# A change to a kernel

A Trainium2 kernel in raw Bass. Each change is traced through the code before it is run; then its result is given, and at the end why.

## The inputs

From the reference program:

~~~python
kernel_name = 'mk_prb_d1_jaxref_r4_551a56'
~~~

The reference program's inputs, by name, type and shape:

~~~text
L0_attn_x: float32 [8, 1024, 512]
L0_attn_Wq: float32 [256, 512]
L0_attn_Wk: float32 [256, 512]
L0_attn_Wv: float32 [512, 512]
L0_attn_Wog: float32 [512, 512]
L0_attn_Wig: float32 [8, 512]
L0_attn_big: float32 [8]
L0_attn_Wfg: float32 [8, 512]
L0_attn_bfg: float32 [8]
L0_attn_gamma: float32 [8, 64]
L0_attn_Wout: float32 [512, 512]
L0_ffn_w_gate: float32 [2048, 512]
L0_ffn_w_up: float32 [2048, 512]
L0_ffn_w_down: float32 [512, 2048]
~~~

## The kernel

This version passes the check below. Parts that the changes do not touch are left out, as marked.

~~~python
from contextlib import ExitStack
import concourse.bass as bass
from concourse import mybir
ALU = mybir.AluOpType
ACT = mybir.ActivationFunctionType
AX = mybir.AxisListType
F32 = mybir.dt.float32
F32R = mybir.dt.float32r
F16 = mybir.dt.float16
BF16 = mybir.dt.bfloat16
I32 = mybir.dt.int32
P = 128
D = 512
KC = D // P
BATCH, SEQ = 8, 1024
BLOCK = 256
NCH = BLOCK // P
NB = BATCH * SEQ // BLOCK
PER_SEQ = SEQ // BLOCK
NH, DQ, DV = 8, 32, 64
NG = 2
HG = NH // NG
assert HG == KC
VW = DV + 2
GW = HG * VW
HID = 2048
NJ = HID // P
GR = 40
G_LOW = 64
NU = 2 * NH * DQ
XS = 2.0 ** 8
WS = 2.0 ** 14
HS = 2.0 ** -50
OS = 2.0 ** 10
QKS = 2.0 ** 5
CAP = 15.0
LN_EPS, EPS = 1e-5, 1e-6
USES = (["gates", "q", "k", "v0", "v1", "ffn0", "ffn1", "ffn2", "ffn3", "wT", "ffn4", "wbc", "kT", "ffn5", "o0",
         "ffn6", "st0", "ffn7", "ffn8", "st1", "ffn9", "ffn10", "st2", "ffn11", "hoT0", "ffn12", "st3", "o1",
         "ffn13", "att0", "ffn14", "ffn15", "hoT1", "xT0", "xT1", "att1"])
NUSE = len(USES)
assert NUSE % 3 == 0
def bank_no(name):
    return USES.index(name) % 3
def uses_of(b, before=NUSE):
    return len(USES[b:before:3])
AFTER = {j: [] for j in range(NJ)}
# ... lines 48 to 54 left out
AFTER[8] = ["es2", "pv1", "center0"]
AFTER[9] = ["scale0", "xn1"]
AFTER[10] = ["heads0", "es3", "pv2"]
AFTER[11] = ["hoT0"]
AFTER[12] = ["pv3", "o1", "center1"]
AFTER[13] = ["att0", "scale1"]
AFTER[14] = ["heads1"]
AFTER[15] = ["hoT1", "xT0", "xT1"]
UNIT_IN = {j + 1: int(step[-1]) for j in AFTER for step in AFTER[j] if step.startswith("pv")}
SLOT = 2048
GCOLS = KC * GR
SLOTS = {"qk": 0, "v": 1, "o": 2, "out": 3, "g": 4, "u": 8, "d": 12}
PARTS = {"gates": 1, "qk": 1, "v": 1, "o": 1, "out": 1, "g": 4, "u": 4, "d": 4}
WNAMES = list(PARTS)
NS = len(WNAMES)
NSLOT = 16
GROUPS = [["gates", "qk", "v"], ["g"], ["u"], ["d"], ["o"], ["out"]]
POOL_LOW = [("qk", 0), ("v", 0), ("g", 0), ("g", 2), ("u", 0)]
PE_LOW = [("g", 1), ("g", 3), ("u", 1)]
def pieces(names):
    return [(n, k) for n in names for k in range(PARTS[n])]
ORDER = pieces(n for names in GROUPS for n in names)
NPIECES = len(ORDER)
def low_done(piece):
    before = ORDER[:ORDER.index(piece) + 1]
    for own in (POOL_LOW, PE_LOW):
        if piece in own:
            return len([p_ for p_ in before if p_ in own])
    return len([p_ for p_ in before if p_ not in POOL_LOW and p_ not in PE_LOW])
START = 1
DVE_OWN = 58
class Count:
    def __init__(self, sem, per):
        self.sem, self.per, self.k = sem, per, 0
    def step(self, ins):
        self.k += 1
        ins.then_inc(self.sem, 1)
    def settle(self, eng, i):
        eng.wait_ge(self.sem, i * self.per + self.k)
    def close(self):
        assert self.k == self.per, (self.k, self.per)
def mlstm_mlp_kernel(nc, x, w_dram, gate_bias, gamma, out):
    ctx = ExitStack()
    with ctx:
        def sb(name, shape, dt):
            return ctx.enter_context(nc.sbuf_tensor(name, shape, dt))
        def pb(name):
            return ctx.enter_context(nc.psum_tensor(name, [P, 512], F32))
        def sem(name):
            return ctx.enter_context(nc.semaphore(name))
        slots = sb("weights", [P, NSLOT, 2, SLOT], F16)
        w_gates = sb("parts_gates", [P, KC, P], F16)
        def in_slot(name):
            return slots[:, SLOTS[name], :, :]
# ... lines 109 to 112 left out
        w_g = slots[:, SLOTS["g"]:SLOTS["g"] + KC, :, :]
        w_u = slots[:, SLOTS["u"]:SLOTS["u"] + KC, :, :]
        w_d = slots[:, SLOTS["d"]:SLOTS["d"] + 4, :, :].rearrange("p s h (j f) -> p s h j f", j=4)
        ident = sb("ident", [P, P], F32)
        spread = sb("spread", [P, NG, P], F32R)
        diag = sb("diag", [P, NH], F32)
        own_head = sb("own_head", [P, GW], F32)
        restart = sb("restart", [NH, BLOCK], F32)
        keep = sb("keep", [P, NB + 1], F32)
        ones = sb("ones", [NH, P], F32)
        amax = sb("amax", [P, NPIECES], F32)
        amax_own = sb("amax_own", [P, NS], F32)
        amax_row = sb("amax_row", [NH, NS], F32)
        amax_diag = sb("amax_diag", [NH, NS], F32)
        amax_all = sb("amax_all", [P, NS], F32)
        amax_out = sb("amax_out", [P, KC], F32)
        out_scale = sb("out_scale", [P, KC], F32)
        minus_one = sb("minus_one", [P, P], F16)
        scale_diag = {n: sb(f"scale_{n}", [P, P], F32) for n in ("g", "u")}
        pow2 = sb("pow2", [P, NS], F32)
        wscale = sb("wscale", [P, NS], F32)
        unscale = sb("unscale", [P, NS + 4], F32)
        bias = sb("bias", [GR, 1], F32)
        gam = sb("gam", [P, KC], F32)
        half_pow = sb("half_pow", [P, NH], F32)
        begun = sb("begun", [1, 16], F32)
        ln_eps = sb("ln_eps", [P, NCH], F32)
        xs = sb("xs", [P, NCH], F32)
        minus_xs = sb("minus_xs", [P, NCH], F32)
        sc = {n: i for i, n in enumerate(WNAMES)}
        xt = sb("xt", [P, KC, 2, BLOCK], F16)
        we_r = sb("we_r", [GR, BLOCK], F32R)
        pair_r = sb("pair_r", [P, NH, P], F16)
        pair_l = sb("pair_l", [P, BLOCK], F16)
        sizes = [("qs", 512), ("qi", 512), ("kf", 512), ("kt", 512),
                 ("v", NCH * NH * VW), ("to", 512), ("pm", 1024), ("lf", 256), ("ip", 256), ("bc", 256),
                 ("mm", 256), ("upd", GW), ("num", NH * VW),
# ... lines 150 to 161 left out
        def in_arena(n):
            return arena[:, n * SLOT:(n + 1) * SLOT]
        def as_f32(n):
            return slots[:, n, :, :].rearrange("p h n -> p (h n)").bitcast(F32)
# ... lines 166 to 197 left out
        HB = 3
# ... lines 199 to 216 left out
        w_max_all = sem("w_max_all")
        w_diag = sem("w_diag")
        w_low_full = sem("w_low_full")
        w_split_act = sem("w_split_act")
# ... lines 221 to 228 left out
        pool_set = sem("pool_set")
        ready_set = sem("ready_set")
        first_xt = sem("first_xt")
        x_loaded = sem("x_loaded")
# ... lines 233 to 258 left out
        num_ready = sem("num_ready")
        state_ready = sem("state_ready")
        centered = sem("centered")
        squared = sem("squared")
# ... lines 263 to 274 left out
        def high(name, k):
            return w_gates[:, :, 0:GR] if name == "gates" else slots[:, SLOTS[name] + k, 0, :]
        def low(name, k):
            return w_gates[:, :, G_LOW:G_LOW + GR] if name == "gates" else slots[:, SLOTS[name] + k, 1, :]
        def staged(name, k):
            w = stage[name, k]
            return w.rearrange("p (k f) -> p k f", k=KC) if name == "gates" else w
        def wait_split(eng, name, k):
            n = low_done((name, k))
            if (name, k) in POOL_LOW:
                eng.wait_ge(w_split_pool, n)
            elif (name, k) in PE_LOW:
                eng.wait_ge(w_split_act, n)
            else:
                eng.wait_ge(w_split, n)
        low_banks = (*work, o_bank)
        def bank(name):
            return work[bank_no(name)]
        def free_of(name):
            return work_free[bank_no(name)]
        def wait_bank(eng, i, name):
            n, b = USES.index(name), bank_no(name)
            eng.wait_ge(work_free[b], START + i * uses_of(b) + uses_of(b, n))
        def wait_full(eng, i, name):
            eng.wait_ge(work_full, i * NUSE + USES.index(name) + 1)
        def wait_drained(eng, i, name):
            b = bank_no(name)
            eng.wait_ge(work_free[b], START + i * uses_of(b) + uses_of(b, USES.index(name)) + 1)
        block = ctx.enter_context(nc.Block())
        x_blocks = x.rearrange("(i c p) d -> i p c d", c=NCH, p=P)
        out_blocks = out.rearrange("(i c p) d -> i p c d", c=NCH, p=P)
        @block.sync
        def _(sp):
# ... lines 308 to 310 left out
            for n, k in ORDER:
                if (n, k) == ("d", 3):
                    wait_split(sp, "qk", 0)
                if n == "out":
                    wait_split(sp, "v", 0)
                step = GCOLS if n == "gates" else SLOT
                sp.dma_start(stage[n, k], w_dram[n][:, k * step:(k + 1) * step]).then_inc(w_loaded[n, k], 16)
            with sp.Fori(0, NB) as i:
                sp.wait_ge(res_copied, NCH * (i + 1))
                sp.dma_start(xin, x_blocks[bass.ds((i + 1) % NB, 1), :, :, :]).then_inc(x_loaded, 16)
                sp.wait_ge(res_done, START + NCH * (i + 1))
                sp.dma_start(out_blocks[bass.ds(i, 1), :, :, :], res).then_inc(out_stored, 16)
            sp.wait_ge(x_loaded, 16 * (NB + 1))
            sp.wait_ge(out_stored, START + 16 * NB)
        @block.gpsimd
        def _(pool):
            g = nc.gpsimd
            own_k = [0]
            def link(ins):
                own_k[0] += 1
                ins.then_inc(pool_set, 1)
                pool.wait_ge(pool_set, own_k[0])
            def norm_factors(i, own):
                own.step(g.tensor_tensor(rstd, mean_var[:, :, 1], ln_eps[:, :], ALU.add))
                own.settle(pool, i)
                own.step(g.tensor_tensor(rstd, rstd, half_pow[:, 0:NCH], ALU.pow))
                own.settle(pool, i)
                own.step(g.tensor_tensor(shift, rstd, minus_xs[:, :], ALU.mult))
                own.settle(pool, i)
                own.step(g.tensor_tensor(rstd, rstd, xs[:, :], ALU.mult))
                g.tensor_tensor(shift, shift, mean_var[:, :, 0], ALU.mult).then_inc(factors_ready, 1)
            link(g.memset(ident[:, :], 0.0))
            link(g.affine_select(out=ident[:, :], in_=ident[:, :], compare_op=ALU.not_equal, fill=1.0, base=0,
                                 pattern=[[-1, P]], channel_multiplier=1))
            link(g.memset(ones[:, :], 1.0))
# ... lines 346 to 368 left out
            def pool_low(n, k):
                pool.wait_ge(w_hi, ORDER.index((n, k)) + 1)
                g.tensor_tensor(low(n, k), staged(n, k), high(n, k), ALU.subtract).then_inc(w_split_pool, 1)
# ... lines 372 to 394 left out
            for n, started in enumerate((*work_free, out_stored, res_done, exp_done, p_ready, num_ready, ho_ready,
                                         state_ready)):
                g.memset(begun[0:1, n:n + 1], 0.0).then_inc(started, START)
            wait_split(pool, "out", 0)
            link(g.memset(v[:, :, :, DV:DV + 1], 1.0))
            g.memset(v[:, :, :, DV + 1:VW], 0.0).then_inc(ready_set, 1)
            pool.wait_ge(ready_set, 1)
            with pool.Fori(0, NB) as i:
                own = Count(pool_own, 8)
                def pair(c):
                    g.tensor_tensor(pair_r[0:GR, :, :],
                                    uhl[0:GR, c * P:(c + 1) * P].unsqueeze(1).broadcast_to((GR, NH, P)),
                                    diag[0:GR, :].unsqueeze(2).broadcast_to((GR, NH, P)),
                                    ALU.mult).then_inc(pair_ready, 1)
                pool.wait_ge(parts_ready, i + 1)
                pair(0)
                for j in range(NJ):
# ... lines 412 to 414 left out
                    for step in AFTER[j]:
                        if step.startswith("es"):
                            k = int(step[-1])
                            pool.wait_ge(exp_done, START + i * 4 + k + 1)
                            own.step(g.tensor_tensor(begun[0:1, 15:16], half_pow[0:1, 0:1], half_pow[0:1, 1:2],
                                                     ALU.add))
# ... lines 421 to 434 left out
        def _(act):
            s = nc.scalar
            def high_part(n, k):
                if n == "u":
                    wait_split(act, "g", k)
                elif n == "d":
                    wait_split(act, "u", k)
                elif n == "out":
                    wait_split(act, "o", 0)
                w, scale = staged(n, k), wscale[:, sc[n]:sc[n] + 1]
                if (n, k) in POOL_LOW:
                    s.activation(w, w, ACT.Copy, scale=scale).then_inc(w_in_place, 1)
                    act.wait_ge(w_in_place, low_done((n, k)))
                    s.activation(high(n, k), w, ACT.Copy).then_inc(w_hi, 1)
                elif n == "out":
                    for c in range(KC):
                        part = slice(c * D, (c + 1) * D)
                        s.activation(high(n, k)[:, part], w[:, part], ACT.Copy,
                                     scale=out_scale[:, c:c + 1]).then_inc(w_hi, 1)
                else:
                    s.activation(high(n, k), w, ACT.Copy, scale=scale).then_inc(w_hi, 1)
            def low_from_pe(n, k):
                act.wait_ge(w_low_full, low_done((n, k)))
                for c in range(KC):
                    ins = s.activation(low(n, k)[:, c * D:(c + 1) * D], low_banks[c][:, :], ACT.Copy)
                ins.then_inc(w_split_act, 1)
            def x_high(i, c, src):
                s.activation(xt[:, :, 0, c * P:(c + 1) * P], src.rearrange("p (k t) -> p k t", k=KC),
                             ACT.Copy).then_inc(xt_hi, 1)
            def norm_x(i, c):
                act.wait_ge(factors_ready, i + 1)
                s.activation(xn[:, c, :], xin[:, c, :], ACT.Identity, bias=shift[:, c:c + 1],
                             scale=rstd[:, c:c + 1]).then_inc(xn_ready, 1)
            for c in range(NCH):
                norm_x(0, c)
                act.wait_ge(first_xt, c + 1)
                x_high(0, c, (e_bank, s_bank)[c][:, :])
            for r, names in enumerate(GROUPS):
                act.wait_ge(w_scaled, r + 2 if names == ["out"] else r + 1)
                for n, k in pieces(names):
                    high_part(n, k)
                    if (n, k) == ("g", 2):
                        low_from_pe("g", 1)
                    elif (n, k) == ("u", 0):
                        low_from_pe("g", 3)
                    elif (n, k) == ("u", 2):
                        low_from_pe("u", 1)
            act.wait_ge(w_unscaled, 1)
            act.wait_ge(ready_set, 1)
            with act.Fori(0, NB) as i:
                own = Count(act_own, 2)
                wait_full(act, i, "gates")
                s.activation(lf[0:GR, :], bank("gates")[G_LOW:G_LOW + GR, 0:BLOCK], ACT.Copy).then_inc(gates_low, 1)
                wait_drained(act, i, "gates")
                own.step(s.activation(tg[0:GR, :], lf[0:GR, :], ACT.Tanh, bias=bias[:, 0:1],
                                      scale=unscale[0:GR, 0:1]))
                own.settle(act, i)
                own.step(s.activation(lf[0:NH, :], tg[32:32 + NH, :], ACT.Exp, scale=-CAP))
                own.settle(act, i)
                s.activation(lf[0:NH, :], lf[0:NH, :], ACT.Ln, bias=1.0).then_inc(log_f_ready, 1)
                wait_full(act, i, "q")
                s.activation(at["qs"], bank("q")[:, :], ACT.Copy,
                             scale=unscale[:, NS:NS + 1]).then_inc(free_of("q"), 1)
                wait_full(act, i, "k")
                s.activation(at["kf"], bank("k")[:, :], ACT.Copy,
                             scale=unscale[:, sc["qk"]:sc["qk"] + 1]).then_inc(free_of("k"), 1)
                wait_drained(act, i, "k")
                s.activation(qp[:, 0, :, :], qs, ACT.Copy, scale=unscale[:, NS + 2:NS + 3]).then_inc(qk_hi, 1)
                s.activation(kp[:, 0, :, :], kf, ACT.Copy, scale=unscale[:, NS + 2:NS + 3]).then_inc(qk_hi, 1)
                for c in range(NCH):
                    wait_full(act, i, f"v{c}")
                    s.activation(v[:, c, :, 0:DV], bank(f"v{c}")[:, :].rearrange("p (h e) -> p h e", h=NH), ACT.Copy,
                                 scale=unscale[:, sc["v"]:sc["v"] + 1]).then_inc(free_of(f"v{c}"), 1)
                act.wait_ge(out_stored, START + 16 * i)
                act.wait_ge(x_loaded, 16 * (i + 1))
                for c in range(NCH):
                    s.activation(res[:, c, :], xin[:, c, :], ACT.Copy).then_inc(res_copied, 1)
                for j in range(NJ):
# ... lines 513 to 515 left out
                    s.activation(tt[:, j % 2, :], bank(f"ffn{j}")[:, 0:BLOCK], ACT.Tanh,
                                 scale=unscale[:, sc["g"]:sc["g"] + 1]).then_inc(tanh_done, 1)
                    wait_drained(act, i, f"ffn{j}")
                    s.activation(hh[:, j % HB, 0, :], tt[:, j % 2, :], ACT.Copy).then_inc(h_hi, 1)
# ... lines 520 to 522 left out
                    for step in AFTER[j]:
                        k = int(step[-1]) if step[-1].isdigit() else 0
                        if step == "wT":
                            wait_full(act, i, "wT")
# ... lines 527 to 532 left out
                        elif step in ("o0", "o1"):
                            wait_full(act, i, step)
                            act.wait_ge(ho_ready, START + i * NCH + k)
                            s.activation(to, bank(step)[:, :], ACT.Tanh,
                                         scale=unscale[:, sc["o"]:sc["o"] + 1]).then_inc(free_of(step), 1)
                        elif step.startswith("pv"):
                            act.wait_ge(pv_full, i * 4 + k + 1)
                            act.wait_ge(ho_ready, START + i * NCH + k // 2)
                            s.activation(num[:, HG * (k % 2):HG * (k % 2) + HG, :],
                                         o_bank[:, 0:GW].rearrange("p (h e) -> p h e", h=HG),
# ... lines 543 to 557 left out
        def _(dve):
            d = nc.vector
            k = [0]
            def link(ins):
                k[0] += 1
                ins.then_inc(dve_set, 1)
                dve.wait_ge(dve_set, k[0])
            def maximum(n, k):
                dve.wait_ge(w_loaded[n, k], 16)
                c = ORDER.index((n, k))
                if n == "out":
                    link(d.tensor_reduce(amax_out[:, :], stage[n, k].rearrange("p (k f) -> p k f", k=KC), AX.X,
                                         ALU.max, apply_absolute_value=True))
                    link(d.tensor_tensor(amax_out[:, :], amax_out[:, :], gam[:, :], ALU.mult))
                    link(d.tensor_reduce(amax[:, c:c + 1], amax_out[:, :], AX.X, ALU.max, apply_absolute_value=True))
                    return
                link(d.tensor_reduce(amax[:, c:c + 1], stage[n, k], AX.X, ALU.max, apply_absolute_value=True))
            def own_maximum(r):
                names = GROUPS[r]
                c, a = ORDER.index((names[0], 0)), sc[names[0]]
                if PARTS[names[0]] > 1:
                    ins = d.tensor_reduce(amax_own[:, a:a + 1], amax[:, c:c + PARTS[names[0]]], AX.X, ALU.max)
                else:
                    ins = d.tensor_copy(amax_own[:, a:a + len(names)], amax[:, c:c + len(names)])
                ins.then_inc(w_max, 1)
            def row_maximum(r):
                n = len(GROUPS[r])
                dve.wait_ge(w_turned, r + 1)
                row = d.tensor_reduce(amax_row[0:n, r:r + 1], acc[0][0:n, r % 4 * P:r % 4 * P + P], AX.X, ALU.max)
                if n == 1:
                    row.then_inc(w_max_row, 1)
                else:
                    link(row)
                    d.tensor_scalar(amax_diag[0:n, 0:n], ident[0:n, 0:n], amax_row[0:n, r:r + 1], None,
                                    ALU.mult).then_inc(w_max_row, 1)
            def scales(r):
                n = len(GROUPS[r])
                a = sc[GROUPS[r][0]]
                b = a + n
                dve.wait_ge(w_max_all, r + 1)
                link(d.tensor_scalar(amax_all[:, a:b], acc[1][:, 8 * r:8 * r + n], 1e-30, None, ALU.max))
                link(d.tensor_scalar(pow2[:, a:b].bitcast(I32), amax_all[:, a:b].bitcast(I32), 0x7F800000, None,
                                     ALU.bitwise_and))
                link(d.reciprocal(wscale[:, a:b], pow2[:, a:b]))
                d.tensor_scalar(wscale[:, a:b], wscale[:, a:b], WS, None, ALU.mult).then_inc(w_scaled, 1)
                dve.wait_ge(w_scaled, r + 1)
            def low_part(n, k):
                dve.wait_ge(w_hi, ORDER.index((n, k)) + 1)
                if n == "out":
                    for c in range(KC):
                        part = slice(c * D, (c + 1) * D)
                        dve.wait_ge(w_hi, ORDER.index((n, k)) + 1 + c)
                        ins = d.scalar_tensor_tensor(out=low(n, k)[:, part], in0=staged(n, k)[:, part],
                                                     scalar=out_scale[:, c:c + 1], in1=high(n, k)[:, part],
                                                     op0=ALU.mult, op1=ALU.subtract)
                    ins.then_inc(w_split, 1)
                    return
                d.scalar_tensor_tensor(out=low(n, k), in0=staged(n, k), scalar=wscale[:, sc[n]:sc[n] + 1],
                                       in1=high(n, k), op0=ALU.mult, op1=ALU.subtract).then_inc(w_split, 1)
            def scale_on_diagonal(n):
                d.tensor_scalar(scale_diag[n][:, :], ident[:, :], wscale[:, sc[n]:sc[n] + 1], None,
                                ALU.mult).then_inc(w_diag, 1)
            def stats(step):
                for c in range(NCH):
                    step(d.bn_stats(bn6[:, c, :], xin[:, c, :]))
            def means():
                for c in range(NCH):
                    d.bn_aggr(mean_var[:, c, :], bn6[:, c, :]).then_inc(stats_ready, 1)
            def x_low(i, c, src, done):
                dve.wait_ge(xt_hi, NCH * i + c + 1)
                d.tensor_tensor(xt[:, :, 1, c * P:(c + 1) * P], src.rearrange("p (k t) -> p k t", k=KC),
                                xt[:, :, 0, c * P:(c + 1) * P], ALU.subtract).then_inc(done, 1)
            back = 1.0 / (XS * WS)
            def factor(name, f):
                link(d.tensor_scalar(unscale[:, sc[name]:sc[name] + 1], pow2[:, sc[name]:sc[name] + 1], f, None,
                                     ALU.mult))
            dve.wait_ge(x_loaded, 16)
            stats(link)
            means()
            dve.wait_ge(consts, 1)
            maximum("gates", 0)
            maximum("qk", 0)
            maximum("v", 0)
            own_maximum(0)
            maximum("g", 0)
            row_maximum(0)
            for c in range(NCH):
                x_low(0, c, (e_bank, s_bank)[c][:, :], xt_ready)
            scales(0)
            maximum("g", 1)
            low_part("gates", 0)
            maximum("g", 2)
            maximum("g", 3)
            own_maximum(1)
            for name, f in (("gates", back / CAP), ("qk", back), ("v", back)):
                factor(name, f)
            row_maximum(1)
            link(d.tensor_scalar(unscale[:, NS:NS + 1], unscale[:, sc["qk"]:sc["qk"] + 1], float(DQ) ** -0.5, None,
                                 ALU.mult))
            link(d.tensor_scalar(unscale[:, NS + 2:NS + 3], wscale[:, sc["qk"]:sc["qk"] + 1], QKS / WS, None,
                                 ALU.mult))
            scales(1)
            link(d.tensor_scalar(minus_one[:, :], ident[:, :], -1.0, None, ALU.mult))
            scale_on_diagonal("g")
            maximum("u", 0)
            maximum("u", 1)
            maximum("u", 2)
            maximum("u", 3)
            own_maximum(2)
            link(d.tensor_scalar(unscale[:, NS + 3:NS + 4], pow2[:, sc["qk"]:sc["qk"] + 1], 1.0 / QKS, None,
                                 ALU.mult))
            link(d.tensor_tensor(unscale[:, NS + 3:NS + 4], unscale[:, NS + 3:NS + 4], unscale[:, NS + 3:NS + 4],
                                 ALU.mult))
            row_maximum(2)
            dve.wait_ge(small_loaded, 32)
            link(d.tensor_scalar(bias[:, :], bias[:, :], 1.0 / CAP, None, ALU.mult))
            factor("g", back / 2)
            scales(2)
            scale_on_diagonal("u")
            maximum("d", 0)
            maximum("d", 1)
            maximum("d", 2)
            maximum("d", 3)
            own_maximum(3)
            link(d.tensor_tensor(unscale[:, NS + 1:NS + 2], pow2[:, sc["g"]:sc["g"] + 1],
                                 pow2[:, sc["u"]:sc["u"] + 1], ALU.mult))
            row_maximum(3)
            maximum("o", 0)
            own_maximum(4)
            scales(3)
            row_maximum(4)
            link(d.tensor_tensor(unscale[:, NS + 1:NS + 2], unscale[:, NS + 1:NS + 2],
                                 pow2[:, sc["d"]:sc["d"] + 1], ALU.mult))
            link(d.tensor_scalar(unscale[:, NS + 1:NS + 2], unscale[:, NS + 1:NS + 2], 2.0 ** 5 / WS, None,
                                 ALU.mult))
            maximum("out", 0)
            own_maximum(5)
            scales(4)
            factor("o", back / 2)
            row_maximum(5)
            low_part("u", 2)
            scales(5)
            d.tensor_scalar(out_scale[:, :], gam[:, :], wscale[:, sc["out"]:sc["out"] + 1], None,
                            ALU.mult).then_inc(w_scaled, 1)
            dve.wait_ge(w_scaled, len(GROUPS) + 1)
            d.tensor_scalar(unscale[:, sc["out"]:sc["out"] + 1], pow2[:, sc["out"]:sc["out"] + 1],
                            1.0 / (WS * OS * 2), None, ALU.mult).then_inc(w_unscaled, 1)
            low_part("u", 3)
            for n in range(4):
                low_part("d", n)
            low_part("o", 0)
            low_part("out", 0)
            dve.wait_ge(w_unscaled, 1)
            dve.wait_ge(ready_set, 1)
            def add_mlstm(i, c):
                wait_full(dve, i, f"att{c}")
                dve.wait_ge(res_copied, i * NCH + c + 1)
                d.scalar_tensor_tensor(out=res[:, c, :], in0=bank(f"att{c}")[:, :],
                                       scalar=unscale[:, sc["out"]:sc["out"] + 1], in1=res[:, c, :],
                                       op0=ALU.mult, op1=ALU.add).then_inc(free_of(f"att{c}"), 1)
            with dve.Fori(0, NB) as i:
                own = Count(dve_own, DVE_OWN)
                def stack(h):
                    rows = slice(h * DQ, (h + 1) * DQ)
                    for n, (q_part, k_part) in enumerate(((0, 0), (1, 0), (0, 1))):
                        to_ = slice((h + n) % HG * DQ, ((h + n) % HG + 1) * DQ)
                        d.tensor_copy(qq[to_, :, h, :], qp[rows, q_part, :, :]).then_inc(stacks_ready, 1)
                        d.tensor_copy(kk[to_, :, h, :], kp[rows, k_part, :, :]).then_inc(stacks_ready, 1)
                dve.wait_ge(gates_low, i + 1)
                d.tensor_tensor(lf[0:GR, :], bank("gates")[0:GR, 0:BLOCK], lf[0:GR, :],
                                ALU.add).then_inc(free_of("gates"), 1)
                dve.wait_ge(log_f_ready, i + 1)
                own.step(d.tensor_scalar(lf[0:NH, :], lf[0:NH, :], -1.0, None, ALU.mult))
                own.step(d.tensor_scalar(ip[0:NH, :], tg[0:NH, :], CAP, None, ALU.mult))
                own.settle(dve, i)
                own.step(d.tensor_tensor_scan(bc[0:NH, :], restart[:, :], lf[0:NH, :], 0.0, ALU.mult, ALU.add))
# ... lines 734 to 739 left out
                for c in range(NCH):
                    span, end = slice(c * P, (c + 1) * P), c * P + P - 1
                    prev = m_carry if c == 0 else mm[0:NH, c * P - 1:c * P]
                    own.step(d.tensor_scalar(wr[0:NH, span], uu[0:NH, span], prev, -1.0, ALU.subtract, ALU.mult))
                    own.step(d.tensor_scalar(wr[32:32 + NH, span], aa[0:NH, span], uu[0:NH, end:end + 1], None,
                                             ALU.subtract))
                d.tensor_scalar(wr[64:64 + NH, :], mm[0:NH, :], -1.0, None, ALU.mult).then_inc(rows_ready, 1)
                own.step(d.tensor_copy(uhl[0:NH, :], uu[0:NH, :]))
                own.step(d.tensor_copy(a_hi[0:NH, :], aa[0:NH, :]))
                own.step(d.tensor_copy(pair_l[64:64 + NH, :], aa[0:NH, :]))
                own.settle(dve, i)
                own.step(d.tensor_scalar(m_carry, mm[0:NH, BLOCK - 1:BLOCK], keep[0:NH, bass.ds(i + 1, 1)], None,
                                         ALU.mult))
                own.step(d.tensor_tensor(uhl[32:32 + NH, :], uu[0:NH, :], uhl[0:NH, :], ALU.subtract))
                d.tensor_tensor(pair_l[96:96 + NH, :], aa[0:NH, :], a_hi[0:NH, :],
                                ALU.subtract).then_inc(parts_ready, 1)
                dve.wait_ge(qk_hi, 2 * (i + 1))
                own.step(d.scalar_tensor_tensor(out=qp[:, 1, :, :], in0=qs, scalar=unscale[:, NS + 2:NS + 3],
                                                in1=qp[:, 0, :, :], op0=ALU.mult, op1=ALU.subtract))
                own.step(d.scalar_tensor_tensor(out=kp[:, 1, :, :], in0=kf, scalar=unscale[:, NS + 2:NS + 3],
                                                in1=kp[:, 0, :, :], op0=ALU.mult, op1=ALU.subtract))
                own.settle(dve, i)
                for j in range(NJ):
# ... lines 763 to 770 left out
                    for step in AFTER[j]:
                        k_ = int(step[-1]) if step[-1].isdigit() else 0
                        if step.startswith("stack"):
                            stack(k_)
# ... lines 775 to 798 left out
                        elif step.startswith("es"):
                            dve.wait_ge(s_full, i * 4 + k_ + 1)
                            dve.wait_ge(masked, i * 4 + k_ + 1)
                            d.scalar_tensor_tensor(out=pm[:, k_ % 2, :], in0=s_bank[:, :],
                                                   scalar=unscale[:, NS + 3:NS + 4], in1=pm[:, k_ % 2, :],
                                                   op0=ALU.mult, op1=ALU.mult).then_inc(p_ready, 1)
                        elif step.startswith("pv"):
# ... lines 806 to 811 left out
                            d.scalar_tensor_tensor(out=state[:, g, :], in0=state[:, g, :],
                                                   scalar=decay[:, g, c:c + 1], in1=upd, op0=ALU.mult,
                                                   op1=ALU.add).then_inc(state_ready, 1)
                            if k_ == 3:
                                dve.wait_ge(state_ready, START + i * 5 + 4)
                                d.tensor_scalar(at["state"], at["state"], keep[:, bass.ds(i + 1, 1)], None,
                                                ALU.mult).then_inc(state_ready, 1)
                        elif step.startswith("center"):
                            dve.wait_ge(num_ready, START + i * 4 + 2 * k_ + 2)
                            own.step(d.tensor_reduce(hsum, num[:, :, 0:DV], AX.X, ALU.add))
                            own.settle(dve, i)
                            own.step(d.tensor_scalar(mu, hsum, 1.0 / DV, None, ALU.mult))
                            own.settle(dve, i)
                            d.tensor_tensor(num[:, :, 0:DV], num[:, :, 0:DV],
# ... lines 826 to 831 left out
                            own.settle(dve, i)
                            own.step(d.tensor_scalar(den, den, EPS, None, ALU.add))
                            own.settle(dve, i)
                            own.step(d.reciprocal(rden, den))
# ... lines 836 to 866 left out
                for c in range(NCH):
# ... lines 868 to 870 left out
                    wait_drained(dve, i, f"att{c}")
                    d.scalar_tensor_tensor(out=res[:, c, :], in0=acc[c][:, :], scalar=unscale[:, NS + 1:NS + 2],
                                           in1=res[:, c, :], op0=ALU.mult, op1=ALU.add).then_inc(res_done, 1)
                own.close()
        @block.tensor
        def _(pe):
            t = nc.tensor
            def three(dst, w, a, first, last):
                t.matmul(dst, w[0], a[0], start=first, stop=False, skip_group_check=True)
                t.matmul(dst, w[0], a[1], start=False, stop=False, skip_group_check=True)
                return t.matmul(dst, w[1], a[0], start=False, stop=last, skip_group_check=True)
            def by_feature(dst, w, f0, f1):
                for k in range(KC):
                    mm_ = three(dst, (w[:, 0, k, f0:f1], w[:, 1, k, f0:f1]), (xt[:, k, 0, :], xt[:, k, 1, :]),
                                k == 0, k == KC - 1)
                return mm_
            def by_token(dst, c, w):
                span = slice(c * P, (c + 1) * P)
                for k in range(KC):
                    mm_ = three(dst, (xt[:, k, 0, span], xt[:, k, 1, span]), (w[:, 0, k, :], w[:, 1, k, :]),
                                k == 0, k == KC - 1)
                return mm_
            pe.wait_ge(consts, 1)
            for c in range(NCH):
                pe.wait_ge(xn_ready, c + 1)
                for k in range(KC):
                    tr = t.transpose((e_bank, s_bank)[c][:, k * P:(k + 1) * P], xn[:, c, k * P:(k + 1) * P],
                                     ident[:, :])
                tr.then_inc(first_xt, 1)
            def low_by_pe(n, k):
                i_ = low_done((n, k))
                pe.wait_ge(w_diag, 1 if n == "g" else 2)
                pe.wait_ge(w_hi, ORDER.index((n, k)) + 1)
                if i_ > 1:
                    pe.wait_ge(w_split_act, i_ - 1)
                for c in range(KC):
                    part = slice(c * D, (c + 1) * D)
                    t.matmul(low_banks[c][:, :], scale_diag[n][:, :], staged(n, k)[:, part], start=True, stop=False)
                    mm_ = t.matmul(low_banks[c][:, :], minus_one[:, :], high(n, k)[:, part], start=False, stop=True)
                mm_.then_inc(w_low_full, 1)
            for r, names in enumerate(GROUPS):
                n, a = len(names), sc[names[0]]
                pe.wait_ge(w_max, r + 1)
                t.transpose(acc[0][0:n, r % 4 * P:r % 4 * P + P], amax_own[:, a:a + n],
                            ident[:, :]).then_inc(w_turned, 1)
                pe.wait_ge(w_max_row, r + 1)
                row = amax_row[0:n, r:r + 1] if n == 1 else amax_diag[0:n, 0:n]
                t.matmul(acc[1][:, 8 * r:8 * r + n], ones[0:n, :], row, start=True, stop=True).then_inc(w_max_all, 1)
                if names == ["g"]:
                    low_by_pe("g", 1)
                elif names == ["u"]:
                    low_by_pe("g", 3)
                elif names == ["o"]:
                    low_by_pe("u", 1)
            pe.wait_ge(w_split_act, len(PE_LOW))
            pe.wait_ge(xt_ready, NCH)
            with pe.Fori(0, NB) as i:
                def down(j):
                    pe.wait_ge(h_ready, i * NJ + j + 1)
                    for c in range(NCH):
                        if j == 0:
                            pe.wait_ge(res_done, START + i * NCH)
                        span = slice(c * P, (c + 1) * P)
                        h = hh[:, j % HB, :, :]
                        mm_ = three(acc[c][:, :], (h[:, 0, span], h[:, 1, span]), (w_d[:, j // 4, 0, j % 4, :], w_d[:, j // 4, 1, j % 4, :]),
                                    j == 0, j == NJ - 1)
                        if j == NJ - 1:
                            mm_.then_inc(acc_full, 1)
                def project(c):
                    wait_drained(pe, i, f"hoT{c}")
                    for n in range(KC):
                        mm_ = three(bank(f"att{c}")[:, :], (ho[:, 0, n, :], ho[:, 1, n, :]),
                                    (w_out[:, 0, n, :], w_out[:, 1, n, :]), n == 0, n == KC - 1)
                    mm_.then_inc(work_full, 1)
                wait_bank(pe, i, "gates")
                pe.wait_ge(work_free[bank_no("xT1")], START + i * uses_of(bank_no("xT1")))
                for k in range(KC):
                    for half in range(2):
# ... lines 949 to 959 left out
                for j in range(NJ):
                    name = f"ffn{j}"
                    wait_bank(pe, i, name)
                    if j in UNIT_IN:
                        pe.wait_ge(p_ready, START + i * 4 + UNIT_IN[j] + 1)
                    for k in range(KC):
                        if j in UNIT_IN:
# ... lines 967 to 977 left out
                    for step in AFTER[j]:
                        k = int(step[-1]) if step[-1].isdigit() else 0
                        if step in USES:
                            wait_bank(pe, i, step)
                        if step == "wT":
                            pe.wait_ge(we_ready, i + 1)
                            for c in range(NCH):
                                tr = t.transpose(bank(step)[:, c * 72:(c + 1) * 72], we[0:72, c * P:(c + 1) * P],
                                                 ident[0:72, 0:72])
                            tr.then_inc(work_full, 1)
                        elif step == "wbc":
# ... lines 989 to 993 left out
                        elif step == "kT":
                            wait_drained(pe, i, "k")
                            for c in range(NCH):
                                for g in range(NG):
                                    n = c * NG + g
                                    tr = t.transpose(bank(step)[:, n * P:(n + 1) * P], kf[:, g, c * P:(c + 1) * P],
                                                     ident[:, :])
                            tr.then_inc(work_full, 1)
                        elif step.startswith("es"):
                            c, g = k // 2, k % 2
                            span = slice(c * P, (c + 1) * P)
                            pe.wait_ge(pair_ready, i * NCH + c + 1)
                            pe.wait_ge(exp_done, START + i * 4 + k)
                            t.matmul(e_bank[:, :], pair_l[:, span], pair_r[:, g * HG:(g + 1) * HG, :], start=True,
                                     stop=True).then_inc(e_full, 1)
                            pe.wait_ge(stacks_ready, (i + 1) * 6 * HG)
                            pe.wait_ge(p_ready, START + i * 4 + k)
                            for h in range(HG):
                                mm_ = t.matmul(s_bank[:, h * P:(h + 1) * P], kk[:, g, h, span], qq[:, g, h, span],
                                               start=True, stop=True)
                            mm_.then_inc(s_full, 1)
                        elif step in ("o0", "o1"):
                            by_token(bank(step)[:, :], k, w_o).then_inc(work_full, 1)
                        elif step.startswith("pv"):
                            c, g = k // 2, k % 2
                            span = slice(c * P, (c + 1) * P)
                            pe.wait_ge(qi_ready, i + 1)
                            pe.wait_ge(state_ready, START + i * 5 + (k - 1 if c else 0))
                            pe.wait_ge(num_ready, START + i * 4 + k)
                            t.matmul(o_bank[:, 0:GW], qi[:, g, span], state[:, g, :], start=True, stop=False,
                                     skip_group_check=True)
                            wait_drained(pe, i, f"v{c}")
                            wait_bank(pe, i, f"st{k}")
                            wait_drained(pe, i, "kT")
                            t.matmul(bank(f"st{k}")[:, 0:GW], kt[:, c, g * P:(g + 1) * P],
                                     v[:, c, g * HG:(g + 1) * HG, :], start=True,
                                     stop=True).then_inc(work_full, 1)
                        elif step.startswith("xT"):
                            pe.wait_ge(xn_ready, NCH * (i + 1) + k + 1)
                            for n in range(KC):
                                tr = t.transpose(bank(step)[:, n * P:(n + 1) * P], xn[:, k, n * P:(n + 1) * P],
                                                 ident[:, :])
                            tr.then_inc(work_full, 1)
                        elif step.startswith("hoT"):
                            pe.wait_ge(ho_ready, START + i * NCH + k + 1)
                            for n in range(KC):
                                tr = t.transpose(bank(step)[:, n * P:(n + 1) * P], hof[:, n * P:(n + 1) * P],
                                                 ident[:, :])
                            tr.then_inc(work_full, 1)
                        elif step == "att0":
# ... lines 1044 to 1048 left out
def kernel(L0_attn_x, L0_attn_Wq, L0_attn_Wk, L0_attn_Wv, L0_attn_Wog, L0_attn_Wig, L0_attn_big, L0_attn_Wfg,
# ... lines 1050 to 1053 left out
    def tiles(w):
        a = np.asarray(w).T
        return np.ascontiguousarray(a.reshape(-1, P, a.shape[1]).transpose(1, 0, 2)).reshape(P, -1)
# ... lines 1057 to 1070 left out
    ap = {n: nc.dram_tensor(f"{n}_dram", a.shape, F32, kind="ExternalInput").ap() for n, a in arrays.items()}
    out = nc.dram_tensor("out_dram", (BATCH * SEQ, D), F32, kind="ExternalOutput").ap()
# ... lines 1073 to 1076 left out
~~~

## The check

Each version is built for the chip and then run in the instruction-level simulator with its race detector on. The run must end, and the outputs must be finite and agree with the reference within bounds. A version can fail by a data race, a semaphore race, a deadlock, NaN or inf, wrong values, a read of memory that it has not written, or a refusal by the build. The simulator fills memory that was never written with NaN and refuses most reads of bytes that still belong to an earlier tile.

## Change 1, to the kernel above

~~~diff
--- before.py
+++ after.py
@@ -473,14 +473,15 @@
                 act.wait_ge(w_scaled, r + 2 if names == ["out"] else r + 1)
                 for n, k in pieces(names):
                     high_part(n, k)
-                    if (n, k) == ("g", 2):
+                    if (n, k) == ("g", 3):
                         low_from_pe("g", 1)
-                    elif (n, k) == ("u", 0):
+                    elif (n, k) == ("u", 2):
                         low_from_pe("g", 3)
-                    elif (n, k) == ("u", 2):
+                    elif (n, k) == ("d", 3):
                         low_from_pe("u", 1)
             act.wait_ge(w_unscaled, 1)
-            act.wait_ge(ready_set, 1)
+            act.wait_ge(state_ready, START)
+            wait_split(act, "out", 0)
             with act.Fori(0, NB) as i:
                 own = Count(act_own, 2)
                 wait_full(act, i, "gates")
@@ -636,6 +637,7 @@
             means()
             dve.wait_ge(consts, 1)
             maximum("gates", 0)
+            link(d.tensor_scalar(minus_one[:, :], ident[:, :], -1.0, None, ALU.mult))
             maximum("qk", 0)
             maximum("v", 0)
             own_maximum(0)
@@ -657,7 +659,6 @@
             link(d.tensor_scalar(unscale[:, NS + 2:NS + 3], wscale[:, sc["qk"]:sc["qk"] + 1], QKS / WS, None,
                                  ALU.mult))
             scales(1)
-            link(d.tensor_scalar(minus_one[:, :], ident[:, :], -1.0, None, ALU.mult))
             scale_on_diagonal("g")
             maximum("u", 0)
             maximum("u", 1)
@@ -666,8 +667,8 @@
             own_maximum(2)
             link(d.tensor_scalar(unscale[:, NS + 3:NS + 4], pow2[:, sc["qk"]:sc["qk"] + 1], 1.0 / QKS, None,
                                  ALU.mult))
-            link(d.tensor_tensor(unscale[:, NS + 3:NS + 4], unscale[:, NS + 3:NS + 4], unscale[:, NS + 3:NS + 4],
-                                 ALU.mult))
+            link(d.tensor_scalar(unscale[:, NS + 3:NS + 4], unscale[:, NS + 3:NS + 4], unscale[:, NS + 3:NS + 4],
+                                 None, ALU.mult))
             row_maximum(2)
             dve.wait_ge(small_loaded, 32)
             link(d.tensor_scalar(bias[:, :], bias[:, :], 1.0 / CAP, None, ALU.mult))
@@ -679,15 +680,15 @@
             maximum("d", 2)
             maximum("d", 3)
             own_maximum(3)
-            link(d.tensor_tensor(unscale[:, NS + 1:NS + 2], pow2[:, sc["g"]:sc["g"] + 1],
-                                 pow2[:, sc["u"]:sc["u"] + 1], ALU.mult))
+            link(d.tensor_scalar(unscale[:, NS + 1:NS + 2], pow2[:, sc["g"]:sc["g"] + 1],
+                                 pow2[:, sc["u"]:sc["u"] + 1], None, ALU.mult))
             row_maximum(3)
             maximum("o", 0)
             own_maximum(4)
             scales(3)
             row_maximum(4)
-            link(d.tensor_tensor(unscale[:, NS + 1:NS + 2], unscale[:, NS + 1:NS + 2],
-                                 pow2[:, sc["d"]:sc["d"] + 1], ALU.mult))
+            link(d.tensor_scalar(unscale[:, NS + 1:NS + 2], unscale[:, NS + 1:NS + 2],
+                                 pow2[:, sc["d"]:sc["d"] + 1], None, ALU.mult))
             link(d.tensor_scalar(unscale[:, NS + 1:NS + 2], unscale[:, NS + 1:NS + 2], 2.0 ** 5 / WS, None,
                                  ALU.mult))
             maximum("out", 0)
@@ -708,7 +709,8 @@
             low_part("o", 0)
             low_part("out", 0)
             dve.wait_ge(w_unscaled, 1)
-            dve.wait_ge(ready_set, 1)
+            dve.wait_ge(state_ready, START)
+            wait_split(dve, "out", 0)
             def add_mlstm(i, c):
                 wait_full(dve, i, f"att{c}")
                 dve.wait_ge(res_copied, i * NCH + c + 1)
@@ -920,7 +922,7 @@
                     low_by_pe("g", 1)
                 elif names == ["u"]:
                     low_by_pe("g", 3)
-                elif names == ["o"]:
+                elif names == ["out"]:
                     low_by_pe("u", 1)
             pe.wait_ge(w_split_act, len(PE_LOW))
             pe.wait_ge(xt_ready, NCH)
@@ -1017,6 +1019,7 @@
                         elif step.startswith("pv"):
                             c, g = k // 2, k % 2
                             span = slice(c * P, (c + 1) * P)
+                            pe.wait_ge(ready_set, 1)
                             pe.wait_ge(qi_ready, i + 1)
                             pe.wait_ge(state_ready, START + i * 5 + (k - 1 if c else 0))
                             pe.wait_ge(num_ready, START + i * 4 + k)
~~~

### Trace

1. The diff, hunk by hunk.
 - ACT preamble: `low_from_pe("g", 1)`, `("g", 3)` and `("u", 1)` move from after pieces g2, u0, u2 to after g3, u2, d3. They touch `low_banks`, `w_low_full` and `w_split_act`.
 - ACT before its loop: `ready_set` wait replaced by `state_ready >= START` and `wait_split(act, "out", 0)`.
 - DVE: the `minus_one` write moves to just after `maximum("gates", 0)`.
 - DVE: three [P, 1] `tensor_tensor` multiplies become `tensor_scalar` with a pointer scalar, on `unscale` columns NS+3 and NS+1.
 - DVE before its loop: the same replacement of waits as on ACT.
 - PE preamble: `low_by_pe("u", 1)` moves from group `["o"]` to `["out"]`.
 - PE loop: `pe.wait_ge(ready_set, 1)` added in each pv step.

2. Counts needed for the ACT hunk. ORDER is gates 0, qk 1, v 2, g0..g3 3..6, u0..u3 7..10, d0..d3 11..14, o 15, out 16. `low_done` gives PE_LOW: g1 = 1, g3 = 2, u1 = 3. POOL_LOW: qk 1, v 2, g0 3, g2 4, u0 5. The remainder, on `w_split`: gates 1, u2 2, u3 3, d0 4, d1 5, d2 6, d3 7, o 8, out 9.

3. ACT, group g. Pieces g0, g1, g2, g3 run `high_part` with no split wait. After g3, `low_from_pe("g", 1)` waits `w_low_full >= 1`. Does PE supply it? PE in group `["g"]` runs `low_by_pe("g", 1)`, which needs `w_diag >= 1` (DVE, after `scales(1)`) and `w_hi >= 5`, reached at g1. `i_` is 1, so there is no `w_split_act` wait. PE delivers, ACT copies the banks and `w_split_act` becomes 1.

4. ACT, group u, entered at `w_scaled >= 3`. DVE's `scales(2)` needs `w_max_all >= 3`, which PE issues before `low_by_pe("g", 3)`, so nothing circular there.
 - u0: `wait_split(act, "g", 0)` needs `w_split_pool >= 3`, from Pool after `w_hi >= 4`.
 - u1: `wait_split(act, "g", 1)` needs `w_split_act >= 1`, already met by step 3.
 - u2: `wait_split(act, "g", 2)` needs `w_split_pool >= 4`.
 - After u2, `low_from_pe("g", 3)` waits `w_low_full >= 2`. PE needs `w_hi >= 7`, `w_diag >= 1` and `w_split_act >= 1`, all met. `w_split_act` becomes 2.
 - u3: `wait_split(act, "g", 3)` needs `w_split_act >= 2`, met by the line just before.
 So the g moves keep each low part ahead of the u piece that needs it.

5. ACT, group d, entered at `w_scaled >= 4`. DVE reaches `scales(3)` after PE's fourth transpose and broadcast, which have no wait on ACT in group d.
 - d0: `elif n == "d": wait_split(act, "u", k)` gives `w_split_pool >= 5`, from Pool's u0.
 - d1: `wait_split(act, "u", 1)`. Since ("u", 1) is in PE_LOW, this is `eng.wait_ge(w_split_act, 3)`. Who makes the third increment? The only printed increment is `ins.then_inc(w_split_act, 1)` in `low_from_pe`, an ACT instruction. Its third call is now under `elif (n, k) == ("d", 3)`, after d1, d2 and d3 on the same queue. ACT's value is 2 and its own later instruction must raise it. The Trainium skill's VectorE and PSUM pages describe ScalarE's queue as strict FIFO, so the later copy cannot overtake the wait.

6. Could something else raise the semaphore? Pool's low parts post `w_split_pool`, DVE's post `w_split`, PE's post `w_low_full`. Some Pool preamble and helper lines are left out. With `low_done` numbering u1 as exactly 3 and three `low_from_pe` calls, the increments are accounted for by these calls. In the old text the call came after u2, so 3 was reached before d1; that is the order removed here.

7. State when ACT stops: `w_hi` = 12 (d0 done), `w_split_act` = 2. PE goes on through `["d"]` and `["o"]`. In `["out"]` it needs `w_max >= 6` and `w_max_row >= 6`; DVE reaches `own_maximum(5)` and `row_maximum(5)` without ACT. PE then runs `low_by_pe("u", 1)`: `w_diag >= 2`, `w_hi >= 9`, `w_split_act >= 2` all hold, and `w_low_full` becomes 3. Nobody consumes it. PE stops at `pe.wait_ge(w_split_act, len(PE_LOW))`. DVE does u2, u3 and d0, then `low_part("d", 1)` waits `w_hi >= 13` for ever. Pool stops at `wait_split(pool, "out", 0)`, 9 on `w_split`. SP needs later `x_loaded`/`res_copied`, which ACT never posts. No engine enters its loop.

8. Is anything met earlier? `minus_one` reads `ident` after `dve.wait_ge(consts, 1)`, and PE reads it only after `w_diag >= 1`, posted by a later DVE instruction with the link wait between. It closes.

9. The `tensor_scalar` changes. Operand order (out, in, scalar1, None, op) matches `amax_row` used as a pointer scalar in `row_maximum`. All operands are fp32 in SBUF starting at partition 0. The value of `unscale[:, NS+3:NS+4]` as both input and scalar was written by a linked instruction, so it is settled before the read. `pow2` columns for g, u and d come from linked writes in `scales(1..3)`; `scales(3)` precedes the d multiply. Legal, same product.

10. The `state_ready` waits. Pool posts START on it in the last `begun` memset; DVE's loop increments come only after DVE itself passes that wait. `wait_split("out", 0)` adds the staging side. The constant columns of `v`, DV and DV+1, are disjoint from ACT's `0:DV`, and PE's `ready_set` wait precedes the `st` matmul reading `v`. The other pv reader lines are partly left out. These places look sound, and the hang comes before all of them.

11. Weighing. One fault is certain on every schedule: ACT waits for `w_split_act >= 3` at d1 while its own third increment sits behind d3. It needs no timing coincidence, and no race in the earlier printed preamble was found. The forecast is a deadlock in the weight preamble.

Verdict before the run: it deadlocks (chance of passing: 2 in 100).

### Result

The version deadlocked.

~~~text
DeadlockException: Deadlock detected!
simulate(): machine quiescent with 19 timeline(s) still parked — deadlock:
  core 0 I-1453: parked on SemWait { wait: SyncWait { sync_type: semaphore, id: 124, ant_name: Some("w_split_act"), wait_mode: sem_ge_imm, wait_value: Some(3), wait_reg: None }, receive_overhead_ns: 12 }
  core 0 I-225: parked on SemWait { wait: SyncWait { sync_type: semaphore, id: 128, ant_name: Some("w_split"), wait_mode: sem_ge_imm, wait_value: Some(9), wait_reg: None }, receive_overhead_ns: 35 }
  core 0 I-2362: parked on SemWait { wait: SyncWait { sync_type: semaphore, id: 138, ant_name: Some("res_copied"), wait_mode: sem_ge_reg, wait_value: None, wait_reg: Some("SP_tmp_81") }, receive_overhead_ns: 0 }
  core 0 I-413: parked on SemWait { wait: SyncWait { sync_type: semaphore, id: 124, ant_name: Some("w_split_act"), wait_mode: sem_ge_imm, wait_value: Some(3), wait_reg: None }, receive_overhead_ns: 8 }
[cut]
~~~

## Trying a fix

Step 5 found this fault: of the two waits on `w_split_act` for 3, one is ACT's at d1 and the other PE's, as in step 7. I-225 is Pool's `w_split` 9, I-2362 SP's `res_copied`; the rest is cut. The third drain must precede d1; after d0 keeps it late.

~~~diff
--- before.py
+++ after.py
@@ -478,5 +478,5 @@
                     elif (n, k) == ("u", 2):
                         low_from_pe("g", 3)
-                    elif (n, k) == ("d", 3):
+                    elif (n, k) == ("d", 0):
                         low_from_pe("u", 1)
             act.wait_ge(w_unscaled, 1)
~~~

After d0, ACT waits for `w_low_full` 3. PE supplies it in group `out` from `w_hi` 9, `w_diag` 2 and `w_split_act` 2, and DVE reaches `row_maximum(5)` without d1, so no new cycle forms. ACT then posts 3 and d1 proceeds. The remaining risk is a race in the loops, which no engine had entered, from the moved `ready_set` waits; its readers are partly left out. The printed ones are covered, so a pass is likely. Chance of passing: 86 in 100.

The patched version passed the check.

The pass confirms that draining u1's banks after d0 frees d1; it was run in the simulator only, not on a chip. The patch cures the fault and gives up placing that drain after d3, so d1 to d3 now wait for PE's `["out"]` group. The forecast's "in the loops, which no engine had entered" is false: SP was inside its `Fori`. Its remark on `ready_set` readers partly rested on left-out lines. The moved waits were not tested alone.

## Why change 1 failed

The deciding rule comes from the code: an in-order queue cannot pass a wait that only its own later instruction meets. In the kernel before change 1 the third `low_from_pe` stood after `("u", 2)`, ahead of d1, and that order alone protected the wait. The PSUM page of the Trainium skill calls ScalarE's queue strict FIFO, so a chip would hang as well (not run).

The trace in hindsight. The forecast of a deadlock was right, and step 5 decided it. Step 5 is loose in its source: strict FIFO for ScalarE's queue rests on the PSUM and TensorE pages, not on "VectorE and PSUM pages". Step 7 is false in "No engine enters its loop": SP is parked on `res_copied` by a register wait from inside its `Fori`. Step 7 also has "`x_loaded`/`res_copied`, which ACT never posts"; `x_loaded` is posted by SP's own loads and was not ACT's to post. Step 6 rested partly on left-out lines; the parked waits settle that nothing else raised the semaphore to 3. Step 10 called the moved `ready_set` and `state_ready` waits sound; the patched version kept them and passed, which agrees with it.

To carry over. When a step that posts a semaphore is moved later on an engine's queue, evaluate every wait on that semaphore between the old and new places on that same queue, helper functions included, and check that its value is posted before the wait. Check also each other wait in that stretch: the engine that must meet it may itself be waiting for the moved post.
